# A change to a kernel

A Trainium2 kernel in raw Bass. Each change is traced through the code before it is run; then its result is given, and at the end why.

## The inputs

From the reference program:

~~~python
kernel_name = 'mk_xattn_ffn_d1_seqx_r4_30f332'
~~~

The reference program's inputs, by name, type and shape:

~~~text
x: float32 [8, 100, 256]
ctx_1024: float32 [8, 361, 256]
L0_xattn_Wq: float32 [256, 256]
L0_xattn_bq: float32 [256]
L0_xattn_Wk: float32 [256, 256]
L0_xattn_bk: float32 [256]
L0_xattn_Wv: float32 [256, 256]
L0_xattn_bv: float32 [256]
L0_xattn_Wo: float32 [256, 256]
L0_xattn_bo: float32 [256]
L0_ffn_router_w: float32 [256, 8]
L0_ffn_expert_bias: float32 [8]
L0_ffn_w1: float32 [8, 256, 256]
L0_ffn_w2: float32 [8, 256, 256]
L0_ffn_w3: float32 [8, 256, 256]
L0_ffn_sw1: float32 [256, 256]
L0_ffn_sw2: float32 [256, 256]
L0_ffn_sw3: float32 [256, 256]
~~~

## The kernel

This version passes the check below. Parts that the changes do not touch are left out, as marked.

~~~python
from contextlib import ExitStack
from typing import Any, NamedTuple
import numpy as np
import concourse.bass as bass
from concourse import mybir
F32 = mybir.dt.float32
F32R = mybir.dt.float32r
BF16 = mybir.dt.bfloat16
I32 = mybir.dt.int32
U32 = mybir.dt.uint32
ACT = mybir.ActivationFunctionType
ALU = mybir.AluOpType
AX_X = mybir.AxisListType.X
P = 128
BANK = 512
EPS = 1e-5
PARTS = 3
RUNS = [(0, 3, 0), (1, 3, 48), (2, 1, 99)]
PASSES = [(0, 0), (1, 0), (0, 1)]
FIRST = 16512
class Step(NamedTuple):
    pair: Any
    odd: int
    @property
    def n(self):
        return 2 * self.pair + self.odd
    def plus(self, k):
        return Step(self.pair + (self.odd + k) // 2, (self.odd + k) % 2)
def at(n):
    return Step(n // 2, n % 2)
def row(ap, n):
    return ap[bass.ds(n, 1)].rearrange("a r c -> (a r) c")
def row_of(ap, n):
    return ap[bass.ds(n, 1)].rearrange("a c -> (a c)")
def wait_count(eng, sem, count):
    if isinstance(count, int) and count <= 0:
        return
    eng.wait_ge(sem, count)
def xattn_ffn(nc, x, ctx_in, wq, bq, wk, bk, wv, bv, wo, bo, router_w, expert_bias,
              w1, w2, w3, sw1, sw2, sw3, out):
    B, SQ, D = x.shape
    SK = ctx_in.shape[1]
    H = 16
    HD = D // H
    E, _, F = w1.shape
    KC = D // P
    FC = F // P
    TC = (SK + P - 1) // P
    SKP = TC * P
    LAST = SK - (TC - 1) * P
    SKE = SK + SK % 2
    HG = 4
    G = H // HG
    GQ = HG * SQ
    COPIES = sum(k for _, k, _ in RUNS)
    ROWS = COPIES * HD + PARTS
    ONES = 96
    NT = B * SQ
    HALF = NT // 2
    HB = B // 2
    HM = H // KC
    SCALE = HD ** -0.5
    S_BANKS = TC
    TOPK = 2
    BLOCKS = (TOPK * NT + E * (P - 1)) // P
    VK = 8
    VB = E * VK
    UP = KC * 2 * F
    EW = 2 * UP + KC * 2 * D
    IDTOP = 4095
    FAR = 64
    XG, XB, YB = 8, 3, 4
    with ExitStack() as ctx:
        def place(offset, name, shape, dt=F32):
            return nc.alloc_sbuf_tensor_at(name, shape, dt, offset=offset)
        SIZE = {F32: 4, F32R: 4, I32: 4, U32: 4, BF16: 2}
        top = [FIRST]
        def take(size):
            top[0] += (size + 31) // 32 * 32
            return top[0] - (size + 31) // 32 * 32
        def sb(name, shape, dt=F32):
            size = SIZE[dt]
            for n in shape[1:]:
                size *= n
            return place(take(size), name, shape, dt)
        def sem(name):
            return ctx.enter_context(nc.semaphore(name))
        ONE = 4 * EW
# ... lines 89 to 106 left out
        select = place(middle + 2 * H * HALF, "select", [P, PARTS, HM, ROWS + 1], BF16)
        kp_ahead = place(middle + 2 * H * HALF + 2 * PARTS * HM * (ROWS + 1), "kp_ahead", [P, KC, PARTS, SKE], BF16)
        cx = [place(middle + 2 * ONE + i * 4 * TC * D, f"cx{i}", [P, TC, D]) for i in range(2)]
        kf = place(middle + 2 * ONE + 8 * TC * D, "kf", [P, KC, SKE])
# ... lines 111 to 131 left out
        kr = place(kr_at, "kr", [P, KC, SKE])
        kp = place(kr_at + 2912, "kp", [P, KC, PARTS, SKE], BF16)
        place_onehot = place(kr_at, "place_onehot", [SQ, B * TOPK, P], BF16)
        logitsT = place(kr_at + 4096, "logitsT", [E, NT])
# ... lines 136 to 179 left out
        picked = sb("picked", [SQ, B, TOPK, E])
        chosen = sb("chosen", [SQ, B, E], BF16)
        chosen_sum = sb("chosen_sum", [SQ, E], BF16)
        gate12 = sb("gate12", [SQ, B, TOPK])
        slot = sb("slot", [SQ, B, TOPK], I32)
        slot_place = sb("slot_place", [SQ, B, TOPK], I32)
        slot_run = sb("slot_run", [SQ, B, TOPK], I32)
        slot_block = sb("slot_block", [SQ, B, TOPK])
        ids_i = sb("ids_i", [SQ, B, TOPK], I32)
        id_bits = sb("id_bits", [SQ, B, TOPK, 2], I32)
        id_part = sb("id_part", [SQ, B, TOPK, 2])
        count_i = sb("count_i", [P, P], I32)
        count_f = sb("count_f", [P, P])
        earlier = sb("earlier", [SQ, SQ], BF16)
        ones = sb("ones", [SQ, P], BF16)
        start_i = sb("start_i", [P, E, VK], I32)
        starts = sb("starts", [P, E, VK])
        before_v = sb("before_v", [P, VB])
        used = sb("used", [P, VB])
        used_before = sb("used_before", [P, VB])
        block_at = sb("block_at", [P, 1])
        block_id = sb("block_id", [P, BLOCKS])
        id_scale = sb("id_scale", [P, 1])
        part_i = sb("part_i", [P, 1], I32)
        run_i = sb("run_i", [P, 1], I32)
        run_of = sb("run_of", [P, 1])
        same_v = sb("same_v", [P, VB])
        expert_i = sb("expert_i", [P, 1], I32)
        expert_of = sb("expert_of", [P, 1])
        table = sb("table", [P, BLOCKS])
        idsT = sb("idsT", [P, P])
        row_out = sb("row_out", [P, BLOCKS], I32)
        row_in = sb("row_in", [P, BLOCKS], I32)
        block_expert = sb("block_expert", [1, BLOCKS], I32)
        table_seen = sb("table_seen", [1, 2])
        q_dram = nc.dram_tensor("q_parts", [PARTS, D, NT], BF16, kind="Internal").ap()
        xn_dram = nc.dram_tensor("xn_rows", [NT, D], F32, kind="Internal").ap()
        y_dram = nc.dram_tensor("expert_rows", [NT * TOPK, D], F32, kind="Internal").ap()
        k_dram = [nc.dram_tensor(f"k_parts{i}", [KC, PARTS, HD, HM, SKE], BF16, kind="Internal").ap() for i in range(3)]
        bank = [ctx.enter_context(nc.psum_tensor(f"bank{i}", [P, BANK], F32)) for i in range(8)]
        s_bank = bank[0:3]
        o_bank = bank[3]
        m_bank = bank[4:6]
        MID = range(5, 13)
        max_banks = [4 + h % 2 for h in range(MID.start)]
        max_banks += [(5, 7, 4)[(h - MID.start) % 3] for h in MID]
        max_banks += [4 + (h - MID.stop) % 2 for h in range(MID.stop, H)]
        first_max_banks = [4 + h % 2 for h in range(H)]
        sel_banks = (0, 1, 2, 0)
        first_mt_bank, *mt_bank = [b[ONES:ONES + PARTS, 0:HM * SQ // 2].bitcast(BF16) for b in (bank[3], bank[7], bank[0])]
        g_bank = bank[6:8]
        x2_bank = [(bank[4][:, 0:HALF], bank[5][:, 0:HALF]),
                   (bank[4][:, 0:2 * SQ], bank[4][:, 2 * SQ:4 * SQ]),
                   (bank[4][:, 0:SQ], bank[4][:, SQ:2 * SQ]),
                   (bank[6][:, 0:SQ], bank[6][:, SQ:2 * SQ])]
        logits_bank = [bank[6][0:E, 0:HALF], bank[5][0:E, 0:2 * SQ], bank[7][0:E, 0:2 * SQ]]
        lg_bank = bank[7][0:SQ, 256:256 + HB * E]
        rank_bank = bank[7][0:SQ, 320:320 + HB * E]
        count_bank = bank[3][:, 0:E]
        ids_bank = bank[6][:, 0:P]
        rows_bank = bank[7][:, 448:448 + BLOCKS]
        expert_bank = bank[7][0:1, 480:480 + BLOCKS]
        u_bank = bank[0:2]
        y_bank = bank[2:4]
        ht_bank = bank[4:6]
        xt_bank = bank[6:8]
        s_ones = sem("ident_base")
        s_ident = sem("ident_ready")
        s_const = sem("consts_ready")
        s_kones = sem("k_stack_ones")
        s_bk_mm = sem("k_bias_reordered")
        s_bk = sem("k_bias_ready")
        s_reorder = sem("reordering_ready")
        s_noshift = sem("shift_rows_zeroed")
        s_step = sem("shift_chain")
        s_nrm = sem("norm_chain")
        s_apart = sem("wait_apart")
        s_iota = sem("iota_ready")
        d_x = sem("x_in")
        d_wkv = [sem("wk_in"), sem("wv_in")]
        d_wq = sem("wq_in")
        d_bias = sem("bias_in")
        d_late = sem("late_consts_in")
        s_wkv_hi = sem("wkv_hi_ready")
        s_wkv_lo = sem("wkv_lo_ready")
        s_vec = sem("vector_chain")
        s_gp = sem("pool_chain")
        s_var = sem("var_ready")
        s_rstd = sem("rstd_ready")
        s_xn = sem("xn_ready")
        s_xt_mm = sem("xn_transposed")
        s_xt = sem("xnT_ready")
        s_q_mm = sem("q_projected")
        s_qf = sem("qf_ready")
        s_qp = sem("q_parts_ready")
        d_q = [sem(f"q_parts_stored{i}") for i in range(2)]
        s_noshift_first = sem("first_shift_rows_zeroed")
        s_sel_zero = sem("select_zeroed")
        s_select = sem("select_ready")
        s_sel_mm = sem("first_stack_selected")
        s_sel_ev = sem("first_stack_evacuated")
        d_qst = [sem(f"q_stack_in{i}") for i in range(2)]
        d_cx = [sem(f"ctx_in{i}") for i in range(2)]
        s_ct_mm = sem("ctx_transposed")
        s_ct_hi = sem("ctxT_hi_ready")
        s_ct_lo = sem("ctxT_lo_ready")
        s_k_mm = sem("k_projected")
        s_k_ev = sem("k_evacuated")
        s_v_mm = sem("v_projected")
        s_v_ev = sem("v_evacuated")
        s_kp = sem("k_parts_ready")
        d_k = [sem(f"k_parts_stored_m{m}") for m in range(KC)]
        d_kst = [[sem(f"k_stack{i}_in_m{m}") for m in range(KC)] for i in range(2)]
        s_bv = sem("bv_spread")
        s_bias_mm = sem("bv_times_wo_done")
        s_bias = sem("output_bias_ready")
        s_m_mm = sem("max_scores_done")
        s_m_rd = sem("max_reduced")
        s_mp = sem("shift_parts_ready")
        s_mt_mm = sem("shift_transposed")
        s_mt_ev = sem("shift_evacuated")
        s_s_mm = sem("scores_done")
        s_exp = sem("exp_done")
        s_pv = sem("pv_done")
        s_sums = sem("sums_evacuated")
        s_sums_mm = sem("sums_transposed")
        s_norm = sem("heads_normalised")
        s_ht_mm = sem("heads_transposed")
        s_ht = sem("headsT_ready")
        s_o_mm = sem("attn_out_done")
        s_o_ev = sem("attn_out_added")
        s_xn2 = sem("xn2_ready")
        s_x2_mm = sem("xn2_transposed")
        s_x2_hi = sem("xn2T_hi_ready")
        s_x2_lo = sem("xn2T_lo_ready")
        s_rw_hi = sem("router_w_hi_ready")
        s_rw_lo = sem("router_w_lo_ready")
        s_lt_mm = sem("logitsT_done")
        s_lt = sem("logitsT_ready")
        s_lg_mm = sem("logits_done")
        s_lg = sem("logits_shifted")
        s_ex = sem("router_exp_done")
        s_chosen = sem("experts_chosen")
        s_csum = sem("chosen_summed")
        s_rank_mm = sem("ranks_done")
        s_count_mm = sem("counts_done")
        s_onehot = sem("onehots_ready")
        s_ids_mm = sem("ids_done")
        s_ids = sem("ids_evacuated")
        s_table = sem("table_ready")
        s_rows_mm = sem("rows_done")
        s_rows = sem("rows_ready")
        s_expert = sem("block_experts_ready")
        s_rconst = sem("router_consts_ready")
        d_xn = sem("xn_rows_stored")
        d_w = [sem(f"w_in{i}") for i in range(E + 1)]
        s_w_hi = sem("w_hi_ready")
        s_w_hi_act = sem("w_hi_ready_by_act")
        s_w = sem("w_ready")
        d_g = [sem(f"rows_in{i}") for i in range(XG)]
        s_tx = sem("rows_transposed")
        s_xhi = sem("rowsT_hi_ready")
        s_xlo = sem("rowsT_lo_ready")
        s_up = sem("up_done")
        s_sil = sem("silu_done")
        s_h = sem("hidden_ready")
        s_th = sem("hidden_transposed")
        s_hhi = sem("hT_hi_ready")
        s_hlo = sem("hT_lo_ready")
        s_dn = sem("down_done")
        s_yc = sem("down_lo_evacuated")
        s_y = sem("y_ready")
        d_s = [sem(f"rows_out{i}") for i in range(YB)]
        d_yb = [sem(f"expert_rows_in{b}") for b in range(B)]
        s_first = sem("first_expert_added")
        s_acc = sem("y_added")
        d_out = sem("out_stored")
        LATE = 5
        def chunk_order(g):
            return [1, 2, 0] if g % G == 0 else [0, 1, 2]
        LN2 = [range(0, 2), range(2, HB), range(HB, B - 2), range(B - 2, B - 1), range(B - 1, B)]
        X2 = [range(HB), range(HB, B - 2), range(B - 2, B - 1), range(B - 1, B)]
        ROUTE = [range(HB), range(HB, B)]
        FRONT = 4
        units = [(0, b) for b in range(FRONT)] + [(1, r) for r in range(BLOCKS)] + [(0, b) for b in range(FRONT, B)]
        UNITS = len(units)
        LN2_HI_OF = [1, 1, 1, 1, 2, 2, 3, 4]
        EXP0 = S_BANKS
        PV0 = 2
        O0 = 2
        block = ctx.enter_context(nc.Block())
        def half_batches(half):
            return range(half * HB, half * HB + HB)
        def tokens(part, c, first, last):
            half = first // HALF
            return xT_part[half][part][:, c, first - half * HALF:last - half * HALF]
        def queries(b, first, last, heads):
            cols = slice(b.n % HB * SQ, (b.n % HB + 1) * SQ)
            return qst[b.n // HB][first:last, heads, cols]
        def kp_of(b):
            return kp_ahead if b.n == 1 else kp
        def kp_free(b):
            return 16 * (b.n - (b.n in (1, 2)))
        def shift_bank(b, m):
            return first_mt_bank if b.n == 0 and m == 0 else mt_bank[m]
        def wkv_columns(t, i, by):
            t = t[:, i, :, :].rearrange("p c n -> p (c n)")
            if i:
                return t
            order = "p (m h d) -> p m d h" if by == "h" else "p (m d h) -> p m d h"
            return t.rearrange(order, h=HM, d=HD)
        def weight_parts(e):
            w, raw = (ws, ws_raw) if e == E else (wb, wb_raw)
            i = 0 if e == E else e
            down = [t[:, i, 2 * UP:EW].rearrange("p (c k n) -> p c k n", c=FC, k=2) for t in (w, raw)]
            return ((w[:, i, 0:UP], w[:, i, UP:2 * UP], raw[:, i, UP:2 * UP]),
                    (down[0][:, :, 0, :], down[0][:, :, 1, :], down[1][:, :, 1, :]))
        @block.sync
        def _(sp):
            def load_ctx(b):
                wait_count(sp, s_ct_mm, KC * (b.n - 1))
                sp.dma_start(cx[b.odd][:, 0:TC - 1, :], row(ctx_in, b.n)[0:(TC - 1) * P, :].rearrange(
                    "(c p) d -> p c d", p=P)).then_inc(d_cx[b.odd], 16)
                sp.dma_start(cx[b.odd][0:LAST, TC - 1, :], row(ctx_in, b.n)[(TC - 1) * P:SK, :]).then_inc(d_cx[b.odd], 16)
            def store_k(b, m):
                sp.wait_ge(s_kp, KC * b.n + m + 1)
                sp.dma_start(k_dram[b.n % 3][m].rearrange("k d h t -> (d h) k t"), kp_of(b)[:, m, :, :]).then_inc(d_k[m], 16)
            def stack_k(b, m):
                sp.wait_ge(d_k[m], 16 * (b.n + 1))
                sp.sem_inc(s_apart, 1)
                if b.n >= 2:
                    sp.wait_ge(s_s_mm, TC * (G * (b.n - 2) + G // KC * (m + 1)))
                    sp.sem_inc(s_apart, 1)
                for _, parts, first in RUNS:
                    sp.dma_start(kst[b.odd][first:first + parts * HD, m * HM:(m + 1) * HM, :],
                                 k_dram[b.n % 3][m][0:parts].rearrange("k d h t -> (k d) h t")
                                 ).then_inc(d_kst[b.odd][m], 16)
            def store_q(half, m):
                cols = slice(half * HALF, (half + 1) * HALF)
                sp.wait_ge(s_qp, KC * half + m + 1)
                sp.dma_start(q_dram[:, m * P:(m + 1) * P, cols].rearrange("q p t -> p q t"),
                             qp[:, :, m, cols]).then_inc(d_q[half], 16)
            def stack_q_parts(half):
                built = 0 if half else SQ
                cols = slice(half * HALF + built, (half + 1) * HALF)
                sp.wait_ge(d_q[half], 16 * KC)
                for part, copies, first in RUNS:
                    for k in range(copies):
                        sp.dma_start(qst[half][first + k * HD:first + (k + 1) * HD, :, built:HALF],
                                     q_dram[part, :, cols].rearrange("(h d) t -> d h t", d=HD)).then_inc(d_qst[half], 16)
            def load_weights(e):
                if e < 3:
                    sp.wait_ge(s_wkv_lo, 2)
                    sp.wait_ge(s_bias, 1)
                    sp.wait_ge(d_q[1], 16 * KC)
                elif e < 5:
                    sp.wait_ge(s_s_mm, TC * G * HB)
                elif e == 5:
                    sp.wait_ge(s_ct_mm, KC * B)
                    sp.wait_ge(s_kp, KC * B)
                elif e < E:
                    sp.wait_ge(s_s_mm, TC * G * (B - E + e + 1))
                raw, i = (ws_raw, 0) if e == E else (wb_raw, e)
                up_raw = raw[:, i, UP:2 * UP].rearrange("p (c w n) -> p c w n", c=KC, w=2)
                down_raw = raw[:, i, 2 * UP:EW].rearrange("p (c k n) -> p c k n", c=FC, k=2)
                first, second, third = (sw1, sw3, sw2) if e == E else (w1[e], w3[e], w2[e])
                for dst, w in ((up_raw[:, :, 0, :], first), (up_raw[:, :, 1, :], second), (down_raw[:, :, 1, :], third)):
                    sp.dma_start(dst, w.rearrange("(c p) n -> p c n", p=P)).then_inc(d_w[e], 16)
            def store_rows(batches):
                first, last = batches[0], batches[-1] + 1
                sp.wait_ge(s_xn2, last)
                sp.dma_start(xn_dram[first * SQ:last * SQ, :].rearrange("(b q) d -> q b d", q=SQ),
                             xn[:, first:last, :]).then_inc(d_xn, 16)
            sp.dma_start(wkv_sb[:, 0, :, :], wk.rearrange("(c p) n -> p c n", p=P)).then_inc(d_wkv[0], 16)
            sp.wait_ge(s_const, 2)
            load_ctx(at(0))
            for first, last in ((0, 96), (96, SQ)):
                sp.dma_start(x_all[first:last, :, :], x[:, first:last, :].rearrange("b q d -> q b d")).then_inc(d_x, 16)
            sp.dma_start(wkv_sb[:, 1, :, :], wv.rearrange("(c p) n -> p c n", p=P)).then_inc(d_wkv[1], 16)
            sp.dma_start(wq_sb[:, :, :], wq.rearrange("(c p) n -> p c n", p=P)).then_inc(d_wq, 16)
            sp.dma_start(bq_col[:, :], bq.rearrange("(c p) -> p c", p=P), allow_slow_non_contiguous=True).then_inc(d_bias, 16)
            sp.dma_start(bk_col[:, :], bk.rearrange("(c p) -> p c", p=P), allow_slow_non_contiguous=True).then_inc(d_bias, 16)
            load_ctx(at(1))
            sp.dma_start(wo_sb[:, :, :], wo.rearrange("(c p) n -> p c n", p=P)).then_inc(d_late, 16)
            sp.dma_start(bv_col[:, :], bv.rearrange("(c p) -> p c", p=P), allow_slow_non_contiguous=True).then_inc(d_late, 16)
            sp.dma_start(bo_rows[:, :], bo.partition_broadcast(SQ)).then_inc(d_late, 16)
            sp.dma_start(rw_sb[:, :, :], router_w.rearrange("(c p) e -> p c e", p=P)).then_inc(d_late, 16)
            sp.dma_start(eb_row[:, :], expert_bias.partition_broadcast(SQ)).then_inc(d_late, 16)
            load_ctx(at(2))
            load_ctx(at(3))
            sp.wait_ge(s_kones, 2)
            store_k(at(0), 0)
            store_k(at(0), 1)
            stack_k(at(0), 0)
            store_q(0, 0)
            store_k(at(1), 0)
            store_q(0, 1)
            stack_k(at(0), 1)
            store_k(at(1), 1)
            stack_q_parts(0)
            stack_k(at(1), 0)
            stack_k(at(1), 1)
            store_k(at(2), 0)
            store_k(at(2), 1)
            def iteration(i, weights):
                if i.n == 1:
                    stack_q_parts(1)
                if i.n + 4 < B:
                    load_ctx(i.plus(4))
                stack_k(i.plus(2), 0)
                if i.n + 3 < B:
                    for m in range(KC):
                        store_k(i.plus(3), m)
                if weights is not None:
                    load_weights(weights)
                stack_k(i.plus(2), 1)
                if i.n == 0:
                    for m in range(KC):
                        store_q(1, m)
            for n, e in enumerate((E, None, 0, 1, 2, 3)):
                iteration(at(n), e)
            load_weights(4)
            load_weights(5)
            store_rows(LN2[0])
            store_rows(LN2[1])
            load_weights(6)
            store_rows(LN2[2])
            store_rows(LN2[3])
            load_weights(7)
            store_rows(LN2[4])
            for i in range(YB):
                sp.wait_ge(d_s[i], 16 * (BLOCKS // YB))
            for b in range(B):
                sp.dma_start(yb[:, b, :, :], y_dram[b * SQ * TOPK:(b + 1) * SQ * TOPK, :].rearrange(
                    "(q k) d -> q k d", k=TOPK)).then_inc(d_yb[b], 16)
            for b in range(B):
                sp.wait_ge(s_acc, b + 1)
                sp.dma_start(out[b], x_all[:, b, :]).then_inc(d_out, 16)
            sp.wait_ge(d_out, 16 * B)
        @block.gpsimd
        def _(gp):
            gp.memset(ident[:, :], 0.0).then_inc(s_ones, 1)
            gp.memset(identb[:, :], 0.0).then_inc(s_ones, 1)
            gp.wait_ge(s_ones, 2)
            for t in (ident, identb):
                gp.affine_select(out=t[:, :], in_=t[:, :], compare_op=ALU.not_equal, fill=1.0, base=0,
                                 pattern=[[-1, P]], channel_multiplier=1).then_inc(s_ident, 1)
            gp.memset(half_neg[:, :], -0.5).then_inc(s_gp, 1)
            pair_of_ones = float(np.array([0x3F803F80], np.uint32).view(np.float32)[0])
            gp.wait_ge(s_gp, 1)
            for i in range(2):
                gp.memset(kst[i][ONES:ROWS, :, :].rearrange("r h t -> r (h t)").bitcast(F32), pair_of_ones).then_inc(s_kones, 1)
            gp.wait_ge(s_kones, 2)
            gp.memset(qst[1][ONES:ONES + PARTS, :, :].bitcast(F32), 0.0).then_inc(s_noshift, 1)
            gp.wait_ge(s_noshift, 1)
            def rstd_of(round_, batches):
                cols = slice(batches[0], batches[-1] + 1)
                gp.wait_ge(s_var, round_)
                gp.tensor_tensor(rstd[:, cols], var_eps[:, cols], half_neg[0:SQ, cols], ALU.pow).then_inc(s_rstd, 1)
            gp.wait_ge(s_gp, 1)
            for half in range(2):
                rstd_of(half + 1, half_batches(half))
            gp.iota(count_i[:, :], pattern=[[1, P]], base=0, channel_multiplier=0).then_inc(s_iota, 1)
            gp.iota(start_i[:, :, :], pattern=[[0, E], [P, VK]], base=0, channel_multiplier=0).then_inc(s_iota, 1)
            gp.iota(part_i[:, :], pattern=[[0, 1]], base=0, channel_multiplier=1).then_inc(s_iota, 1)
            gp.iota(ids_i[:, :, :], pattern=[[-SQ * TOPK, B], [-1, TOPK]], base=IDTOP, channel_multiplier=-TOPK
                    ).then_inc(s_iota, 1)
            gp.wait_ge(s_rconst, 1)
            gp.affine_select(out=earlier[:, :], in_=earlier[:, :], compare_op=ALU.is_gt, fill=0.0, base=0,
                             pattern=[[1, SQ]], channel_multiplier=-1).then_inc(s_iota, 1)
            gp.wait_ge(s_iota, 5)
            def split_k(b):
                parts = kp_of(b)
                for m in range(KC):
                    n = 2 * (KC * b.n + m) + 1
                    gp.wait_ge(s_k_ev, KC * b.n + m + 1)
                    gp.tensor_tensor(kr[:, m, :], kf[:, m, :], parts[:, m, 0, :], ALU.subtract).then_inc(s_gp, 1)
                    gp.wait_ge(s_gp, n + 1)
                    wait_count(gp, d_k[m], kp_free(b))
                    gp.sem_inc(s_apart, 1)
                    gp.tensor_copy(parts[:, m, 1, :], kr[:, m, :]).then_inc(s_gp, 1)
                    gp.wait_ge(s_gp, n + 2)
                    gp.tensor_tensor(parts[:, m, 2, :], kr[:, m, :], parts[:, m, 1, :], ALU.subtract).then_inc(s_kp, 1)
            cuts = [0]
            def cut_piece(e, n):
                upper, lower, raw = weight_parts(e)[n]
                cuts[0] += 1
                gp.tensor_copy(upper, raw).then_inc(s_w_hi, 1)
                gp.wait_ge(s_w_hi, cuts[0])
                ins = gp.tensor_tensor(lower, raw, upper.bitcast(F32), ALU.subtract)
                if n:
                    ins.then_inc(s_w, 1)
            def cut_weights(e, shifts=0):
                gp.wait_ge(d_w[e], 48)
                for n in range(2):
                    wait_count(gp, s_mp, shifts + n if shifts else 0)
                    cut_piece(e, n)
            split_k(at(0))
            gp.wait_ge(s_qp, KC)
            for n in range(1, 5):
                split_k(at(n))
            cut_weights(E, KC * 2 + 1)
            split_k(at(5))
            split_k(at(6))
            rstd_of(3, LN2[0])
            cut_weights(0, KC * 4 + 1)
            split_k(at(7))
            cut_weights(1, KC * 5 + 1)
            rstd_of(4, LN2[1])
            cut_weights(2, KC * 6 + 1)
            cut_weights(3, KC * 7 + 1)
            rstd_of(5, LN2[2])
            gp.wait_ge(s_xn2, LN2[2][-1] + 1)
            cut_weights(4)
            gp.wait_ge(d_w[5], 48)
            cut_piece(5, 0)
            rstd_of(6, LN2[3])
            cut_piece(5, 1)
            rstd_of(7, LN2[4])
            gp.wait_ge(s_w_hi_act, 1)
            gp.wait_ge(s_xn2, B)
            for upper, lower, raw in weight_parts(6):
                ins = gp.tensor_tensor(lower, raw, upper.bitcast(F32), ALU.subtract)
            ins.then_inc(s_w, 1)
            def gather(r):
                wait_count(gp, s_tx, r - XG + 1)
                gp.indirect_dma_start(out=xg[r % XG][:, :], out_offset=None, in_=xn_dram,
                                      in_offset=bass.IndirectOffsetOnAxis(ap=row_in[:, r:r + 1].bitcast(U32), axis=0),
                                      bounds_check=NT - 1, oob_is_err=False).then_inc(d_g[r % XG], 16)
            def scatter(r):
                gp.wait_ge(s_y, FRONT + r + 1)
                gp.indirect_dma_start(out=y_dram,
                                      out_offset=bass.IndirectOffsetOnAxis(ap=row_out[:, r:r + 1].bitcast(U32), axis=0),
                                      in_=yr[r % YB][:, :], in_offset=None,
                                      bounds_check=NT * TOPK - 1, oob_is_err=False).then_inc(d_s[r % YB], 16)
# ... lines 615 to 623 left out
        def _(act):
            act.sem_inc(s_exp, EXP0)
            q_bank = bank[0:2]
            def ctx_hi(b):
                wait_count(act, s_v_mm, 2 * (b.n - 1) if b.n > 1 else 0)
                for c in range(KC):
                    act.wait_ge(s_ct_mm, KC * b.n + c + 1)
                    act.activation(ct_part[b.odd][0][:, c, :], m_bank[c][:, 0:SKP], ACT.Copy).then_inc(s_ct_hi, 1)
            def xn_transposed(half):
                cols = slice(half * HALF, (half + 1) * HALF)
                for c in range(KC):
                    act.wait_ge(s_xt_mm, KC * half + c + 1)
                    act.activation(xnT[:, c, cols], bank[2 * half + c][:, 0:HALF], ACT.Copy).then_inc(s_xt, 1)
            def query(half):
                cols = slice(half * HALF, (half + 1) * HALF)
                for m in range(KC):
                    act.wait_ge(s_q_mm, KC * half + m + 1)
                    act.activation(qf[:, m, cols], q_bank[m][:, 0:HALF], ACT.Identity, bias=bq_col[:, m:m + 1])
                    act.activation(qp[:, 0, m, cols], q_bank[m][:, 0:HALF], ACT.Identity,
                                   bias=bq_col[:, m:m + 1]).then_inc(s_qf, 1)
            def evacuate_k(b, m):
                wait_count(act, s_kp, KC * (b.n - 1) + m + 1)
                wait_count(act, d_k[m], kp_free(b))
                act.wait_ge(s_k_mm, KC * b.n + m + 1)
                act.activation(kf[:, m, :], g_bank[m][:, 0:SKE], ACT.Identity, bias=bk_order[:, m:m + 1])
                act.activation(kp_of(b)[:, m, 0, :], g_bank[m][:, 0:SKE], ACT.Identity,
                               bias=bk_order[:, m:m + 1]).then_inc(s_k_ev, 1)
            def evacuate_v(b):
                wait_count(act, s_pv, G * (b.n - 1) + PV0)
                act.wait_ge(s_v_mm, 2 * b.n + 1)
                act.activation(vaug[b.odd][:, 0:TC - 1, :, HD:2 * HD],
                               g_bank[0][:, 0:(TC - 1) * D].rearrange("p (c h d) -> p c h d", h=H, d=HD),
                               ACT.Copy).then_inc(s_v_ev, 1)
                act.wait_ge(s_v_mm, 2 * b.n + 2)
                act.activation(vaug[b.odd][0:LAST, TC - 1, :, HD:2 * HD],
                               g_bank[1][0:LAST, 0:D].rearrange("p (h d) -> p h d", d=HD),
                               ACT.Copy).then_inc(s_v_ev, 1)
            def evacuate_shift(b, m):
                act.wait_ge(s_mt_mm, KC * b.n + m + 1)
                act.activation(queries(b, ONES, ONES + PARTS, slice(m * HM, (m + 1) * HM)),
                               shift_bank(b, m).rearrange("s (h q) -> s h q", h=HM), ACT.Copy).then_inc(s_mt_ev, 1)
            def exponentials(b, g, evacuate_next=False):
                act.wait_ge(s_pv, G * b.n + g - 1 + PV0)
                for n, c in enumerate(chunk_order(g)):
                    act.wait_ge(s_s_mm, TC * (G * b.n + g) + n + 1)
                    rows = P if c < TC - 1 else LAST
                    act.activation(probs[g % 2][0:rows, c, :], s_bank[c][0:rows, 0:GQ], ACT.Exp, scale=SCALE).then_inc(s_exp, 1)
                    if n == 1 and evacuate_next:
                        evacuate_shift(b.plus(1), 0)
            def evacuate_sums(b):
                act.wait_ge(s_pv, G * (b.n + 1) + PV0)
                act.activation(sums[:, :], o_bank[:, 0:G * SQ], ACT.Copy).then_inc(s_sums, 1)
            def evacuate_heads(b):
                act.wait_ge(s_ht_mm, b.n + 1)
                act.activation(headsT[:, :, :], g_bank[0][:, 0:KC * SQ].rearrange("p (c q) -> p c q", c=KC),
                               ACT.Copy).then_inc(s_ht, 1)
            def weights_hi(e):
                act.wait_ge(d_w[e], 48)
                for upper, _, raw in weight_parts(e):
                    ins = act.activation(upper, raw, ACT.Copy)
                ins.then_inc(s_w_hi_act, 1)
            def xn2_hi(n):
                cols = (X2[n][0] * SQ, (X2[n][-1] + 1) * SQ)
                act.wait_ge(s_x2_mm, n + 1)
                for c in range(KC):
                    ins = act.activation(tokens(0, c, *cols), x2_bank[n][c], ACT.Copy)
                ins.then_inc(s_x2_hi, 1)
            def logits_transposed(n):
                cols = (slice(0, HALF), slice(HALF, (B - 2) * SQ), slice((B - 2) * SQ, NT))[n]
                act.wait_ge(s_lt_mm, n + 1)
                act.activation(logitsT[:, cols], logits_bank[n], ACT.Copy).then_inc(s_lt, 1)
            def router_exp(n):
                batches = slice(ROUTE[n][0], ROUTE[n][-1] + 1)
                act.wait_ge(s_lg, n + 1)
                act.activation(ex[:, batches, :], logits[:, batches, :], ACT.Exp).then_inc(s_ex, 1)
            def silu(u):
                rows = P if units[u][0] else SQ
                act.wait_ge(s_up, u + 1)
                wait_count(act, s_h, u - 1)
                act.activation(sil[u % 2][0:rows, :], u_bank[u % 2][0:rows, 0:F], ACT.Silu).then_inc(s_sil, 1)
            def hidden_hi(u):
                rows = P if units[u][0] else SQ
                act.wait_ge(s_th, u + 1)
                wait_count(act, s_dn, u - 1)
                act.activation(hTb[u % 2][0][:, :, 0:rows],
                               ht_bank[u % 2][:, 0:FC * P].rearrange("p (c t) -> p c t", c=FC)[:, :, 0:rows],
                               ACT.Copy).then_inc(s_hhi, 1)
            def rows_hi(r):
                act.wait_ge(s_tx, r + 1)
                wait_count(act, s_up, FRONT + r - XB + 1)
                act.activation(xTb[r % XB][0][:, :, :], xt_bank[r % 2][:, 0:KC * P].rearrange("p (c t) -> p c t", c=KC),
                               ACT.Copy).then_inc(s_xhi, 1)
            def down_lo(u):
                if units[u][0]:
                    act.wait_ge(s_dn, u + 1)
                    wait_count(act, s_y, u - 1)
                    act.activation(yc[u % 2][:, :], y_bank[u % 2][:, D:2 * D], ACT.Copy).then_inc(s_yc, 1)
            def first_stack(n):
                act.wait_ge(s_sel_mm, n + 1)
                act.activation(qst[0][0:ROWS, n * HG:(n + 1) * HG, 0:SQ],
                               bank[sel_banks[n]][0:ROWS, 0:GQ].rearrange("s (h q) -> s h q", h=HG),
                               ACT.Copy).then_inc(s_sel_ev, 1)
            def wkv_hi(i):
                act.wait_ge(d_wkv[i], 16)
                act.activation(wkv_columns(wkv_part[0], i, "d"), wkv_columns(wkv_sb, i, "h"), ACT.Copy).then_inc(s_wkv_hi, 1)
# ... lines 729 to 823 left out
        def _(pe):
            def ctx_transposes(b):
                pe.wait_ge(d_cx[b.odd], 32 * (b.pair + 1))
                wait_count(pe, s_m_rd, H * (b.n - 2))
                for c in range(KC):
                    for t in range(TC):
                        mm = pe.transpose(m_bank[c][:, t * P:(t + 1) * P], cx[b.odd][:, t, c * P:(c + 1) * P], ident[:, :])
                    mm.then_inc(s_ct_mm, 1)
# ... lines 832 to 867 left out
            def max_scores(b, h, banks=max_banks):
                if banks[h] in banks[:h]:
                    last = max(k for k in range(h) if banks[k] == banks[h])
                    pe.wait_ge(s_m_rd, H * b.n + last + 1)
                pe.matmul(bank[banks[h]][0:SQ, 0:SK], queries(b, 0, ROWS, h), kst[b.odd][0:ROWS, h, 0:SK],
                          start=True, stop=True).then_inc(s_m_mm, 1)
            def shift_transpose(b, m):
                pe.wait_ge(s_mp, KC * b.n + m + 1)
                if m == 0 and b.n:
                    pe.wait_ge(s_m_rd, H * b.n + MID.stop)
                for h in range(HM):
                    mm = pe.transpose(shift_bank(b, m)[:, h * SQ:(h + 1) * SQ], mp[m][:, :, h], identb[0:SQ, 0:SQ])
                mm.then_inc(s_mt_mm, 1)
            def scores(b, g, n):
                c = chunk_order(g)[n]
                first, last = c * P, min((c + 1) * P, SK)
                pe.wait_ge(s_exp, TC * (G * b.n + g - 1) + chunk_order(g - 1).index(c) + 1 + EXP0)
                for j in range(HG):
                    h = HG * g + j
                    mm = pe.matmul(s_bank[c][0:last - first, j * SQ:(j + 1) * SQ], kst[b.odd][0:ROWS, h, first:last],
                                   queries(b, 0, ROWS, h), start=True, stop=True)
                mm.then_inc(s_s_mm, 1)
            def context(b, g):
                for n, c in enumerate(chunk_order(g)):
                    pe.wait_ge(s_exp, TC * (G * b.n + g) + n + 1 + EXP0)
                    rows = P if c < TC - 1 else LAST
                    for j in range(HG):
                        mm = pe.matmul(o_bank[32 * j:32 * j + 32, g * SQ:(g + 1) * SQ],
                                       vaug[b.odd][0:rows, c, HG * g + j, :], probs[g % 2][0:rows, c, j * SQ:(j + 1) * SQ],
                                       start=(n == 0), stop=(n == TC - 1))
                mm.then_inc(s_pv, 1)
            def transpose_sums(b):
                pe.wait_ge(s_sums, b.n + 1)
                for g in range(G):
                    mm = pe.transpose(o_bank[0:SQ, g * P:(g + 1) * P], sums[:, g * SQ:(g + 1) * SQ], ident[:, :])
                mm.then_inc(s_sums_mm, 1)
            def transpose_heads(b, bank_free):
                pe.wait_ge(s_norm, b.n + 1)
                pe.wait_ge(*bank_free)
                rows = heads_q[:, :, :].rearrange("q h d -> q (h d)")
                for c in range(KC):
                    mm = pe.transpose(g_bank[0][:, c * SQ:(c + 1) * SQ], rows[:, c * P:(c + 1) * P], ident[0:SQ, 0:SQ])
                mm.then_inc(s_ht_mm, 1)
            def attn_out(b):
                pe.wait_ge(s_ht, b.n + 1)
                for c in range(KC):
                    mm = pe.matmul(g_bank[0][0:SQ, 0:D], headsT[:, c, :], wo_sb[:, c, :], start=(c == 0), stop=(c == KC - 1))
                mm.then_inc(s_o_mm, 1)
            pe.sem_inc(s_pv, PV0)
            pe.wait_ge(s_ident, 2)
            q_bank = bank[0:2]
            def xn_transposes(half):
                pe.wait_ge(s_xn, HB * (half + 1))
                for c in range(KC):
                    for j, b in enumerate(half_batches(half)):
                        mm = pe.transpose(bank[2 * half + c][:, j * SQ:(j + 1) * SQ], xn[:, b, c * P:(c + 1) * P],
                                          ident[0:SQ, 0:SQ])
                    mm.then_inc(s_xt_mm, 1)
            def query(half, m):
                if m == 0:
                    pe.wait_ge(d_wq, 16)
                    pe.wait_ge(s_xt, KC * (half + 1))
                for c in range(KC):
                    mm = pe.matmul(q_bank[m][:, 0:HALF], wq_sb[:, c, m * P:(m + 1) * P],
                                   xnT[:, c, half * HALF:(half + 1) * HALF], start=(c == 0), stop=(c == KC - 1))
                mm.then_inc(s_q_mm, 1)
            def select_heads(n):
                m = n // 2
                pe.wait_ge(s_qp, m + 1)
                if sel_banks[n] in sel_banks[:n]:
                    pe.wait_ge(s_sel_ev, sel_banks.index(sel_banks[n]) + 1)
                for j in range(HG):
                    for part in range(PARTS):
                        mm = pe.matmul(bank[sel_banks[n]][0:ROWS, j * SQ:(j + 1) * SQ], select[:, part, n * HG % HM + j, 0:ROWS],
                                       qp[:, part, m, 0:SQ], start=(part == 0), stop=(part == PARTS - 1))
                mm.then_inc(s_sel_mm, 1)
# ... lines 944 to 1003 left out
            def logits_of(n):
                cols = ((0, HALF), (HALF, (B - 2) * SQ), ((B - 2) * SQ, NT))[n]
                pe.wait_ge(s_x2_lo, (1, 2, 4)[n])
                k = 0
                for c in range(KC):
                    for wi, xi in PASSES:
                        mm = pe.matmul(logits_bank[n], rw_part[wi][:, c, :], tokens(xi, c, *cols),
                                       start=(k == 0), stop=(k == KC * len(PASSES) - 1))
                        k += 1
                mm.then_inc(s_lt_mm, 1)
            def logits_transposes(n):
                pe.wait_ge(s_lt, (1, 3)[n])
                for j, b in enumerate(ROUTE[n]):
                    mm = pe.transpose(lg_bank[:, j * E:(j + 1) * E], logitsT[:, b * SQ:(b + 1) * SQ], ident[0:E, 0:E])
                mm.then_inc(s_lg_mm, 1)
# ... lines 1019 to 1133 left out
            def ids(n):
                pe.wait_ge(s_onehot, n + 1)
                first, last = ROUTE[n][0] * TOPK, (ROUTE[n][-1] + 1) * TOPK
                for j in range(first, last):
                    mm = pe.matmul(ids_bank, block_onehot[:, j, :, :].rearrange("q k v -> q (k v)"), place_onehot[:, j, :],
                                   start=(j == 0), stop=(j == B * TOPK - 1))
                if n == 1:
                    mm.then_inc(s_ids_mm, 1)
            def block_rows():
                pe.wait_ge(s_table, 1)
                pe.matmul(expert_bank, expert_of[:, :], table[:, :], start=True, stop=True)
                pe.wait_ge(s_ids, 1)
                pe.matmul(rows_bank, idsT[:, :], table[:, :], start=True, stop=True).then_inc(s_rows_mm, 1)
            def rows_transposes(r):
                pe.wait_ge(d_g[r % XG], 16 * (r // XG + 1))
                if r == 1:
                    pe.wait_ge(s_expert, 1)
                wait_count(pe, s_xlo, r - 1)
                for c in range(KC):
                    mm = pe.transpose(xt_bank[r % 2][:, c * P:(c + 1) * P], xg[r % XG][:, c * P:(c + 1) * P], ident[:, :])
                mm.then_inc(s_tx, 1)
# ... lines 1155 to 1172 left out
            def hidden_transposes(u):
                rows = P if units[u][0] else SQ
                pe.wait_ge(s_h, u + 1)
                wait_count(pe, s_hlo, u - 1)
                for c in range(FC):
                    mm = pe.transpose(ht_bank[u % 2][:, c * P:c * P + rows], hid[u % 2][0:rows, c * P:(c + 1) * P],
                                      ident[0:rows, 0:rows])
                mm.then_inc(s_th, 1)
# ... lines 1181 to 1236 left out
        def _(ve):
            chain = [0]
            def link(ins):
                chain[0] += 1
                ins.then_inc(s_vec, 1)
                ve.wait_ge(s_vec, chain[0])
            ve.sem_inc(s_o_ev, O0)
            for i in range(2):
                ve.memset(cx[i][:, TC - 1, :], 0.0).then_inc(s_const, 1)
# ... lines 1246 to 1251 left out
            def row_stats(b):
                r = x_all[:, bass.ds(b, 1), :].rearrange("q a d -> q (a d)")
                return ve.bn_stats(stats[:, bass.ds(b, 1), :].rearrange("q a s -> q (a s)"), r)
            def var_and_eps(batches):
                first, last = batches[0], batches[-1]
                for b in batches:
                    ins = row_stats(b)
                link(ins)
                for b in batches:
                    ins = ve.bn_aggr(mv[:, b, :], stats[:, b, :])
                link(ins)
                ve.tensor_scalar(var_eps[:, first:last + 1], mv[:, first:last + 1, 1], EPS, None, ALU.add).then_inc(s_var, 1)
            def normalise_x(ready, round_, batches):
                ve.wait_ge(s_rstd, round_)
                for b in batches:
                    ve.tensor_scalar(xn[:, b, :], x_all[:, b, :], mv[:, b, 0:1], rstd[:, b:b + 1],
                                     ALU.subtract, ALU.mult).then_inc(ready, 1)
            def cut_query(half, m):
                cols = slice(half * HALF, (half + 1) * HALF)
                ve.wait_ge(s_qf, KC * half + m + 1)
                link(ve.tensor_tensor(qr[:, m, cols], qf[:, m, cols], qp[:, 0, m, cols], ALU.subtract))
                link(ve.tensor_copy(qp[:, 1, m, cols], qr[:, m, cols]))
                ve.tensor_tensor(qp[:, 2, m, cols], qr[:, m, cols], qp[:, 1, m, cols], ALU.subtract).then_inc(s_qp, 1)
            def ctx_lo(b):
                for c in range(KC):
                    ve.wait_ge(s_ct_hi, KC * b.n + c + 1)
                    ve.tensor_tensor(ct_part[b.odd][1][:, c, :], m_bank[c][:, 0:SKP],
                                     ct_part[b.odd][0][:, c, :].bitcast(F32), ALU.subtract).then_inc(s_ct_lo, 1)
            def reduce_max(b, h, banks=max_banks):
                ve.wait_ge(s_m_mm, H * b.n + h + 1)
                ve.tensor_reduce(negm[:, h:h + 1, 0], bank[banks[h]][0:SQ, 0:SK], AX_X, ALU.max,
                                 negate=True).then_inc(s_m_rd, 1)
# ... lines 1284 to 1311 left out
            def router_runs():
                link(ve.tensor_scalar(run_i[:, :], part_i[:, :], VB - 1, None, ALU.bitwise_and))
                link(ve.tensor_copy(run_of[:, :], run_i[:, :]))
                ve.tensor_scalar(same_v[:, :], count_f[:, 0:VB], run_of[:, 0:1], float(-FAR), ALU.is_equal, ALU.mult)
                link(ve.tensor_scalar(before_v[:, :], count_f[:, 0:VB], run_of[:, 0:1], None, ALU.is_lt))
                ve.tensor_tensor(before_v[:, :], before_v[:, :], same_v[:, :], ALU.add)
                ve.tensor_copy(id_part[:, :, :, :], id_bits[:, :, :, :])
                link(ve.tensor_scalar(expert_of[0:VB, :], expert_i[0:VB, :], 1.0 / FAR, None, ALU.mult))
# ... lines 1320 to 1342 left out
            def normalise(b):
                ve.wait_ge(s_sums_mm, b.n + 1)
                both = o_bank[0:SQ, 0:2 * D].rearrange("q (h w) -> q h w", h=H)
                ve.reciprocal(rden[:, :], both[:, :, 0]).then_inc(s_nrm, 1)
                ve.wait_ge(s_nrm, b.n + 1)
                ve.tensor_tensor(heads_q[:, :, :], both[:, :, HD:2 * HD],
                                 rden[:, :].unsqueeze(2).to_broadcast([SQ, H, HD]), ALU.mult).then_inc(s_norm, 1)
            def add_attn_out(b):
                ve.wait_ge(s_o_mm, b.n + 1)
                row = x_all[:, bass.ds(b.n, 1), :].rearrange("q a d -> q (a d)")
                ve.tensor_tensor(row, g_bank[0][0:SQ, 0:D], row, ALU.add).then_inc(s_o_ev, 1)
            def weights_lo(i):
                ve.wait_ge(s_wkv_hi, i + 1)
                ve.tensor_tensor(wkv_columns(wkv_part[1], i, "d"), wkv_columns(wkv_sb, i, "h"),
                                 wkv_columns(wkv_part[0].bitcast(F32), i, "d"), ALU.subtract).then_inc(s_wkv_lo, 1)
# ... lines 1358 to 1377 left out
            def iteration(i, project=True, maxima=True, before=True):
                if project:
                    ctx_lo(i.plus(3))
                if maxima:
                    maxima_and_shifts(i.plus(1), before)
                elif before:
                    normalise(i.plus(-1))
            def xn2_lo(n):
                cols = (X2[n][0] * SQ, (X2[n][-1] + 1) * SQ)
                ve.wait_ge(s_x2_hi, n + 1)
                for c in range(KC):
                    ins = ve.tensor_tensor(tokens(1, c, *cols), x2_bank[n][c], tokens(0, c, *cols).bitcast(F32),
                                           ALU.subtract)
                ins.then_inc(s_x2_lo, 1)
# ... lines 1392 to 1404 left out
            def span(n):
                return slice(ROUTE[n][0], ROUTE[n][-1] + 1)
            def wide(t, n):
                return t[:, span(n)].unsqueeze(2).to_broadcast([SQ, len(ROUTE[n]), E])
            def shift_logits(n):
                ve.wait_ge(s_lg_mm, n + 1)
                lg = lg_bank.rearrange("q (b e) -> q b e", e=E)
                link(ve.tensor_reduce(rowmax[:, span(n)], lg, AX_X, ALU.max))
                ve.tensor_tensor(logits[:, span(n), :], lg, wide(rowmax, n), ALU.subtract).then_inc(s_lg, 1)
            def scores_of(n):
                many = len(ROUTE[n])
                ve.wait_ge(s_ex, n + 1)
                link(ve.tensor_reduce(esum[:, span(n)], ex[:, span(n), :], AX_X, ALU.add))
                link(ve.reciprocal(erec[:, span(n)], esum[:, span(n)]))
                link(ve.tensor_tensor(score[:, span(n), :], ex[:, span(n), :], wide(erec, n), ALU.mult))
                link(ve.tensor_tensor(biased[:, span(n), :], score[:, span(n), :],
                                      eb_row[:, :].unsqueeze(1).to_broadcast([SQ, many, E]), ALU.add))
            def top_of(n):
                for b in ROUTE[n]:
                    ins = ve.max(top8[:, b, :], biased[:, b, :])
                link(ins)
                for b in ROUTE[n]:
                    ins = ve.max_index(top8_i[:, b, :], top8[:, b, :], biased[:, b, :])
                link(ins)
            def choose(n):
                for b in ROUTE[n]:
                    ins = ve.tensor_tensor(is12[:, b, :, :], count_f[0:SQ, 0:E].unsqueeze(1).to_broadcast([SQ, TOPK, E]),
                                           top8_i[:, b, 0:TOPK].unsqueeze(2).to_broadcast([SQ, TOPK, E]), ALU.is_equal)
                link(ins)
                ve.tensor_tensor(chosen[:, span(n), :], is12[:, span(n), 0, :], is12[:, span(n), 1, :],
                                 ALU.add).then_inc(s_chosen, 1)
# ... lines 1436 to 1448 left out
            def onehots(n):
                first, last = ROUTE[n][0] * TOPK, (ROUTE[n][-1] + 1) * TOPK
                many = last - first
                if n == 0:
                    for m in range(KC):
                        ve.wait_ge(d_k[m], 16 * B)
                    ve.wait_ge(s_pv, G * (B - 1) + PV0)
                def pairs(t):
                    return t[:, :, :].rearrange("q b k -> q (b k)")[:, first:last]
                ve.tensor_tensor(place_onehot[:, first:last, :], count_f[0:SQ, :].unsqueeze(1).to_broadcast([SQ, many, P]),
                                 pairs(slot_place).unsqueeze(2).to_broadcast([SQ, many, P]), ALU.is_equal)
                link(ve.tensor_tensor(block_hit[:, 0:many, :], count_f[0:SQ, 0:VB].unsqueeze(1).to_broadcast([SQ, many, VB]),
                                      pairs(slot_block).unsqueeze(2).to_broadcast([SQ, many, VB]), ALU.is_equal))
            def block_onehots(n):
                first, last = ROUTE[n][0] * TOPK, (ROUTE[n][-1] + 1) * TOPK
                many = last - first
                for k in range(2):
                    ins = ve.tensor_tensor(block_onehot[:, first:last, k, :], block_hit[:, 0:many, :],
                                           id_part[:, :, :, :].rearrange("q b j k -> q (b j) k")[:, first:last, k:k + 1]
                                           .to_broadcast([SQ, many, VB]), ALU.mult)
                ins.then_inc(s_onehot, 1)
            def gates_of(n):
                for k in range(TOPK):
                    ins = ve.tensor_tensor(picked[:, span(n), k, :], is12[:, span(n), k, :], score[:, span(n), :], ALU.mult)
                link(ins)
                ve.tensor_reduce(gate12[:, span(n), :], picked[:, span(n), :, :], AX_X, ALU.add)
            def block_table():
                ve.wait_ge(s_count_mm, 1)
                link(ve.tensor_tensor(used[:, :].rearrange("p (e k) -> p e k", k=VK),
                                      count_bank.unsqueeze(2).to_broadcast([P, E, VK]), starts[:, :, :], ALU.is_gt))
                link(ve.tensor_tensor(used_before[:, :], used[:, :], before_v[:, :], ALU.mult))
                link(ve.tensor_reduce(block_at[:, :], used_before[:, :], AX_X, ALU.add))
                ve.tensor_scalar(table[:, :], block_id[:, :], block_at[:, 0:1], id_scale[:, 0:1], ALU.is_equal,
                                 ALU.mult).then_inc(s_table, 1)
            def block_rows():
                ve.wait_ge(s_rows_mm, 1)
                ve.tensor_scalar(row_out[:, :], rows_bank, -1.0, float(IDTOP), ALU.mult, ALU.add).then_inc(s_rows, 1)
                ve.wait_ge(s_rows, 1)
                link(ve.tensor_scalar(row_in[:, :], row_out[:, :], 1, None, ALU.logical_shift_right))
                ve.tensor_scalar(row_in[:, :], row_in[:, :], NT - 1, None, ALU.min).then_inc(s_rows, 1)
                ve.tensor_copy(block_expert[:, :], expert_bank).then_inc(s_expert, 1)
            def hidden(u):
                rows = P if units[u][0] else SQ
                ve.wait_ge(s_sil, u + 1)
                wait_count(ve, s_th, u - 1)
                ve.tensor_tensor(hid[u % 2][0:rows, :], u_bank[u % 2][0:rows, F:2 * F], sil[u % 2][0:rows, :],
                                 ALU.mult).then_inc(s_h, 1)
            def hidden_lo(u):
                rows = P if units[u][0] else SQ
                ve.wait_ge(s_hhi, u + 1)
                ve.tensor_tensor(hTb[u % 2][1][:, :, 0:rows],
                                 ht_bank[u % 2][:, 0:FC * P].rearrange("p (c t) -> p c t", c=FC)[:, :, 0:rows],
                                 hTb[u % 2][0][:, :, 0:rows].bitcast(F32), ALU.subtract).then_inc(s_hlo, 1)
            def rows_lo(r):
                ve.wait_ge(s_xhi, r + 1)
                ve.tensor_tensor(xTb[r % XB][1][:, :, :], xt_bank[r % 2][:, 0:KC * P].rearrange("p (c t) -> p c t", c=KC),
                                 xTb[r % XB][0][:, :, :].bitcast(F32), ALU.subtract).then_inc(s_xlo, 1)
# ... lines 1506 to 1515 left out
            def weights_lo_of(e):
                ve.wait_ge(s_w_hi_act, e - 5)
                for upper, lower, raw in weight_parts(e):
                    ins = ve.tensor_tensor(lower, raw, upper.bitcast(F32), ALU.subtract)
                ins.then_inc(s_w, 1)
# ... lines 1521 to 1587 left out
_INS = ['x', 'ctx_1024', 'L0_xattn_Wq', 'L0_xattn_bq', 'L0_xattn_Wk', 'L0_xattn_bk', 'L0_xattn_Wv', 'L0_xattn_bv',
        'L0_xattn_Wo', 'L0_xattn_bo', 'L0_ffn_router_w', 'L0_ffn_expert_bias', 'L0_ffn_w1', 'L0_ffn_w2', 'L0_ffn_w3',
        'L0_ffn_sw1', 'L0_ffn_sw2', 'L0_ffn_sw3']
def kernel(**inputs):
# ... lines 1592 to 1597 left out
    for name in _INS:
        a = _np.ascontiguousarray(inputs[name])
        arrays[f"in_{name}_dram"] = a
        args.append(nc.dram_tensor(f"in_{name}_dram", a.shape, _mybir.dt.from_np(a.dtype), kind="ExternalInput").ap())
    shape = _np.shape(inputs['x'])
    args.append(nc.dram_tensor("out_0_dram", shape, _mybir.dt.float32, kind="ExternalOutput").ap())
    xattn_ffn(nc, *args)
    r = _run(nc, [arrays], core_ids=[0])
    return r.results[0]["out_0_dram"]
~~~

## The check

Each version is built for the chip and then run in the instruction-level simulator with its race detector on. The run must end, and the outputs must be finite and agree with the reference within bounds. A version can fail by a data race, a semaphore race, a deadlock, NaN or inf, wrong values, a read of memory that it has not written, or a refusal by the build. The simulator fills memory that was never written with NaN and refuses most reads of bytes that still belong to an earlier tile.

## Change 1, to the kernel above

~~~diff
--- before.py
+++ after.py
@@ -377,9 +377,9 @@
             cols = slice(b.n % HB * SQ, (b.n % HB + 1) * SQ)
             return qst[b.n // HB][first:last, heads, cols]
         def kp_of(b):
-            return kp_ahead if b.n == 1 else kp
+            return kp_ahead if b.n in (1, 3) else kp
         def kp_free(b):
-            return 16 * (b.n - (b.n in (1, 2)))
+            return 16 * (b.n - (1 if 1 <= b.n <= 4 else 0))
         def shift_bank(b, m):
             return first_mt_bank if b.n == 0 and m == 0 else mt_bank[m]
         def wkv_columns(t, i, by):
@@ -402,6 +402,8 @@
                     "(c p) d -> p c d", p=P)).then_inc(d_cx[b.odd], 16)
                 sp.dma_start(cx[b.odd][0:LAST, TC - 1, :], row(ctx_in, b.n)[(TC - 1) * P:SK, :]).then_inc(d_cx[b.odd], 16)
             def store_k(b, m):
+                wait_count(sp, d_k[m], 16 * b.n)
+                sp.sem_inc(s_apart, 1)
                 sp.wait_ge(s_kp, KC * b.n + m + 1)
                 sp.dma_start(k_dram[b.n % 3][m].rearrange("k d h t -> (d h) k t"), kp_of(b)[:, m, :, :]).then_inc(d_k[m], 16)
             def stack_k(b, m):
~~~

### Trace

1. The diff, hunk by hunk.
 - `kp_of`: batch 3 moves from `kp` to `kp_ahead`; both are `[P, KC, PARTS, SKE]` BF16.
 - `kp_free`: batches 1..4 now give 0, 16, 32, 48 on `d_k[m]`. They gave 0, 16, 48, 64.
 - `store_k`: SP gains a wait `d_k[m] >= 16 * b.n` and a `sem_inc(s_apart, 1)` before the `s_kp` wait.

2. Tenants by batch. `kp_ahead` serves 1, 3; `kp` serves 0, 2, 4, 5, 6, 7. The previous tenant's store must have finished reading before ACT in `evacuate_k` or GpSimd in `split_k` writes.
 - b=2, `kp`, previous 0: 16.
 - b=3, `kp_ahead`, previous 1: 32.
 - b=4, `kp`, previous 2: 48.
 - b=5, `kp`, previous 4: 80. Batch 7: 112, previous 6.
 Each count covers the required store, provided that counts belong to stores in order.

3. Can a later store's engine increments fill an earlier count? The Trainium skill's DMA page warns that two DMAs in flight on one semaphore can satisfy a threshold before the first has landed. Store 2 is issued after `d_k[m] >= 32`, store 3 after 48, and store 4 after 64, by the added line `wait_count(sp, d_k[m], 16 * b.n)`. At most one store per `m` is therefore in flight, and 32 can come only from stores 0 and 1.

4. Where did that matter? Iteration 0 issues `stack_k(2,0)`, then `store_k(3,0)`, `store_k(3,1)`, then `stack_k(2,1)`. On `d_k[1]`, store 3 precedes the wait of `stack_k(2,1)` for 48. Formerly the wait of ACT and GpSimd for 48 ordered store 3 after store 2. With that at 32, the new SP wait for 48 takes over, and `stack_k(2,1)` meets an already full 48.

5. Does the added wait deadlock? `store_k(0)` waits for nothing, since `wait_count` returns at 0. Every later threshold 16·b comes from stores issued earlier on SP: for b=3, stores 0, 1 and 2. Their completion needs no later SP instruction. The producer waits are only loosened, so no cycle is added.

6. Does `s_apart` matter? It is incremented on SP and on GpSimd in `split_k`; no printed line waits on it. The steps are integers, so `16 * b.n` is one too.

7. Is `kp_ahead` still free at batch 3? It starts at `middle + 2*H*HALF` plus the select size, after the `select` bytes, while `cx` starts at `middle + 2 * ONE`. Its address and size are unchanged. Its likely later tenants are expert weights. SP first loads expert 0 in iteration 2. Before that, iteration 1 ran `stack_k(3,0)` and `stack_k(3,1)`, which wait for `d_k[0]` and `d_k[1]` to reach 64. Store 3 has finished reading `kp_ahead` by then. The shared-expert load in iteration 0 has no buffer wait; its region is disjoint from attention storage as far as the printed waits show. Lines 89 to 106 and 111 to 131, with further placements, are left out.

8. Do both readers and writers use the same buffer? ACT writes part 0 with `kp_of(b)`, GpSimd takes `parts = kp_of(b)`, SP stores from `kp_of(b)`. All three agree for batch 3, and `s_kp` orders all three parts before the store: `split_k` waits on `s_k_ev` before its instructions, and its last one raises `s_kp`.

9. DRAM: `k_dram[0]` is rewritten by store 3 after `stack_k(0, m)` read it. Was the dropped wait for 48 what ordered this? That order comes through PE, which consumes `d_kst`, and then `s_k_mm` to `s_kp`; those lines (`project_k`, the PE main order) are left out but unchanged. Batch 4 loses the early wait for 64 on ACT, yet SP itself now waits for 64 before store 4, after `stack_k(3,0)` has waited `s_s_mm >= 18`.

10. Shared scratch `kf` and `kr`: `evacuate_k` still waits `s_kp >= KC*(b.n-1)+m+1`, so batch 3 cannot overwrite `kf` before GpSimd finished batch 2. `kr` is touched only by GpSimd in this phase, with its `s_gp` and `s_kp` uses unchanged; batch b's first `kr` write follows `s_k_ev` of b, which followed `s_kp` of b-1.

11. The end: `place_onehot` over `kr`/`kp` waits `d_k[m] >= 16 * B`, so all eight stores are done.

12. The forecast is a pass. The riskiest new access is batch 3's write to `kp_ahead` while store 2 is in flight: it waits for 32, and the added SP wait makes that count mean store 1 has finished. The remaining doubt is an unseen tenant of `kp_ahead`'s bytes.

Verdict before the run: it passes the check (chance of passing: 88 in 100).

### Result

The version passed the check. It also gave the right result on a Trainium2 chip.

## Why change 1 passed

A near version failed with a semaphore race:

~~~text
SemaphoreRace: SP (I-281) waits for semaphore $150 k_parts_stored_m1 >= 48, which can be met by SP (I-262) (incremented it to 48) and also by SP (I-276) (incremented it to 64): on hardware the wait may pass after either.
~~~

From that version to this one:

~~~diff
--- before.py
+++ after.py
@@ -403,4 +403,6 @@
                 sp.dma_start(cx[b.odd][0:LAST, TC - 1, :], row(ctx_in, b.n)[(TC - 1) * P:SK, :]).then_inc(d_cx[b.odd], 16)
             def store_k(b, m):
+                wait_count(sp, d_k[m], 16 * b.n)
+                sp.sem_inc(s_apart, 1)
                 sp.wait_ge(s_kp, KC * b.n + m + 1)
                 sp.dma_start(k_dram[b.n % 3][m].rearrange("k d h t -> (d h) k t"), kp_of(b)[:, m, :, :]).then_inc(d_k[m], 16)
~~~

The tight place is `stack_k(at(2), 1)`, which waits `d_k[1] >= 48`. Iteration 0 issues `store_k(3, 1)` before it.

In the passing kernel `kp_free(3)` was 48. Batch 3's parts, and so its `s_kp`, came only after store 2 had landed. Change 1 lowers that to 32, because batch 3 now writes `kp_ahead`, last stored by batch 1. Store 3 could then be in flight beside store 2 on one semaphore.

The near version lacks the two lines in `store_k`. Its message names this: SP's wait for `k_parts_stored_m1 >= 48` can be met by I-262, likely store 2, or by I-276, likely store 3. The rule is in the message and in the Trainium skill's DMA page: engine increments of a later DMA can fill an earlier DMA's count.

`wait_count(sp, d_k[m], 16 * b.n)` makes SP wait for 48 before it issues store 3, so only stores 0 to 2 can meet 48. It does the same for 64 before `store_k(4, 1)`, which precedes `stack_k(3, 1)`. For `d_k[0]`, `stack_k(2, 0)` and `stack_k(3, 0)` already wait ahead of the next store.

Buffer reuse holds too: `kp` for batch 4 waits 48, covering store 2, and `kp_ahead` for batch 3 waits 32, covering store 1.

The trace in hindsight. The forecast was right. Steps 3 and 4 decided it, and step 4 names the exact wait of the near version's message.

Step 12 is false in "the added SP wait makes that count mean store 1 has finished". `stack_k(at(1), 0)` and `stack_k(at(1), 1)` stand before `store_k(at(2), 0)` and already wait for 16 * 2 = 32 on each semaphore. What hangs on the added line is on `d_k[1]`: the wait for 48 in `stack_k(at(2), 1)`, the wait for 64 in `stack_k(at(3), 1)`, and, as far as the printed waits show, the wait for 48 before batch 4 writes `kp`.

Steps 7 and 9 rested partly on left-out lines, the placements and `project_k`. The passing run settles for the simulator that no other tenant of `kp_ahead` collides and that `k_dram` reuse is ordered. The right result on the chip agrees but does not prove every schedule.

To carry over. When a second buffer loosens a producer's wait, check whether that wait also kept two DMAs on one semaphore apart, and look on the issuing queue for a later store placed before the wait on the earlier one.
